# A change to a kernel

A Trainium2 kernel in Tile. Each change is traced through the code before it is run; then its result is given, and at the end why.

## The kernel

This version passes the check below. Parts that the changes do not touch are left out, as marked.

~~~python
# ... lines 1 to 5 stand in the diff
from concourse._compat import with_exitstack
from concourse.masks import make_identity
F32 = mybir.dt.float32
U32 = mybir.dt.uint32
AF = mybir.ActivationFunctionType
ALU = mybir.AluOpType
AX = mybir.AxisListType
PSUM = bass.MemoryType.PSUM
P = 128
D = 256
# ... lines 16 to 21 stand in the diff
LOWEST = -3.0e38
PH, PK, PT = 8, 64, 10
PS = 13
HS = PH * PS
NHI, NLO = 128, 32
# ... lines 27 to 35 stand in the diff
    nc = tc.nc
    B = a["x"].shape[0]
    NT = 2 * B
    CAP = B * S
    serial = [0]
    def T(pool, shape, tag, dt=F32, bufs=None):
        serial[0] += 1
        return pool.tile(shape, dt, tag=tag, name=f"{tag}_{serial[0]}", bufs=bufs)
    def pool(stack, name, bufs=1, space=None):
        kw = {} if space is None else {"space": space}
        return stack.enter_context(tc.tile_pool(name=name, bufs=bufs, **kw))
    cst = pool(ctx, "cst")
    xt = []
    for b in range(B):
        t = T(cst, [P, 2, D], f"x{b}")
        nc.sync.dma_start(t, a["x"][b].rearrange("(t p) d -> p t d", p=P))
        xt.append(t)
    ident = T(cst, [P, P], "ident")
    make_identity(nc, ident)
    colv = T(cst, [P, N_COLV], "colv")
# ... lines 56 to 63 stand in the diff
    nc.vector.memset(eps, EPS)
    mv = T(cst, [P, NT, 2], "mv")
    rstd = T(cst, [P, NT], "rstd")
    def col(c, n=1):
        return colv[:, c : c + n]
    def row(c, n):
        return rowv[:, c : c + n]
    def layernorm_stats(wk):
        for i in range(NT):
            st = T(wk, [P, 6], "bnst")
            nc.vector.bn_stats(st, xt[i // 2][:, i % 2, :])
            nc.vector.bn_aggr(mv[:, i, :], st)
        std = T(wk, [P, NT], "std")
        nc.scalar.activation(std, mv[:, :, 1], AF.Sqrt, bias=eps)
        nc.vector.reciprocal(rstd, std)
    def normalized(wk, b):
        xn = T(wk, [P, 2, D], "xn")
        for t in range(2):
            i = 2 * b + t
            nc.vector.tensor_scalar(
# ... lines 84 to 89 stand in the diff
            for t in range(2):
                nc.tensor.transpose(pt[:, dc, t, :], xn[:, t, dc * P : (dc + 1) * P], ident)
        nc.scalar.copy(dst, pt.rearrange("p c t n -> p c (t n)"))
    def project(o, w, c0, n, rhs, stop=True):
        for dc in range(2):
            nc.tensor.matmul(o, lhsT=w[:, dc, c0 : c0 + n], rhs=rhs[:, dc, :], start=dc == 0, stop=stop and dc == 1)
    def project_rows(o, xT, tok, w, c0, n, bias=None):
        nr = o.shape[0]
        if bias is not None:
            nc.tensor.matmul(o, lhsT=ones[:, 0:nr], rhs=bias, start=True, stop=False)
        for dc in range(2):
# ... lines 101 to 285 stand in the diff
        ps = pool(st, "ps3", 2, PSUM)
        ps2 = pool(st, "big3", 2, PSUM)
        NC = 16
        L = 4
        STEPS = NLO // L
        NA, NB = 2 * PT, (PT - 2) * 3
        def route(u, res):
            b, t = divmod(u, 2)
            xn = T(wk, [P, D], "xn")
            nc.scalar.activation(
                xn, xt[b][:, t, :], AF.Identity, bias=shift[:, u : u + 1], scale=rstd[:, u : u + 1]
            )
            pt = T(ps, [P, 2, P], "t1")
            for dc in range(2):
                nc.tensor.transpose(pt[:, dc, :], xn[:, dc * P : (dc + 1) * P], ident)
            xnT = T(wk, [P, 2, P], "xnT", bufs=5)
            nc.scalar.copy(xnT, pt)
            pq = T(ps2, [P, 4, P], "big")
            for c in range(4):
                project(pq[:, c, :], wq, c * P, P, xnT)
            qT = T(wk, [P, 4, P], "qT")
            for c in range(4):
                nc.scalar.activation(qT[:, c, :], pq[:, c, :], AF.Identity, bias=col(C_PBQ + c))
            sc = T(wk, [P, 2 * PH, PK], "sc", bufs=2)
            for c in range(0, 4, 2):
                pS = T(ps2, [P, 2, 2 * P], "big")
                for k in range(2):
                    nc.tensor.matmul(pS[:, k, :], lhsT=qT[:, c + k, :], rhs=keys12, start=True, stop=True)
                nc.scalar.copy(sc[:, 4 * c : 4 * c + 8, :].rearrange("p (c n) k -> p c (n k)", c=2), pS)
            yield
            v = T(wk, [P, 2 * PH, 16], "v")
            vi = T(wk, [P, 2 * PH, 16], "vi", U32)
            for g in range(2 * PH):
                scratch = T(wk, [P, PK], "scratch", bufs=2)
                nc.vector.max(out=v[:, g, 0:8], in_=sc[:, g, :])
                nc.vector.max_index(out=vi[:, g, 0:8], in_max=v[:, g, 0:8], in_values=sc[:, g, :])
                nc.vector.match_replace(
                    out=scratch, in_to_replace=v[:, g, 0:8], in_values=sc[:, g, :], imm_value=LOWEST
# ... lines 324 to 346 left out
            bv = T(wk, [P, PH, 16], "bv")
# ... lines 348 to 366 left out
            X = T(wk, [P, 3, PH, NA + NB], "X")
# ... lines 368 to 396 left out
        def turned(slots):
            pt = T(ps, [HS, 3, P], "t1")
            for i in range(3):
                nc.tensor.transpose(pt[:, i, :], slots[:, i].rearrange("p h s -> p (h s)"), ident)
            wij = T(wk, [HS, 3, P], "wij", bufs=2)
            nc.scalar.copy(wij, pt)
            return wij
# ... lines 404 to 434 left out
        def dense(acc, xnT, gate, s, held):
            if s < STEPS:
# ... lines 437 to 439 left out
                hg = T(wk, [NHI, L, P], "hg", bufs=4)
                nc.scalar.activation(hg, ph, AF.Gelu)
                nc.gpsimd.tensor_tensor(hg, hg, gate[:, s * L : (s + 1) * L, :], ALU.mult)
                held.append(hg)
            if s >= LAG:
                hg = held.pop(0)
                for i in range(L):
                    l = (s - LAG) * L + i
                    nc.tensor.matmul(acc, lhsT=hg[:, i, :], rhs=w_up[:, l, :], start=l == 0, stop=l == NLO - 1)
        nc.sync.dma_start(out[CAP : CAP + P, :], a["zeros"][0:P, 0:D])
        for r in range(0, NE * CAP, 8 * P):
            nc.sync.dma_start(rows[r : r + 8 * P, :], a["zeros"])
        layernorm_stats(wk)
        shift = T(w3, [P, NT], "shift")
        nc.vector.scalar_tensor_tensor(shift, mv[:, :, 0], -1.0, rstd, ALU.mult, ALU.mult)
        routed = spreading = summing = None
        with tc.manual_schedule(engines={mybir.EngineType.PE}):
            for v in range(NT + 3):
                res = {}
                routing = route(v, res) if v < NT else iter(())
                if spreading is not None:
                    gate = T(wk, [NHI, NLO, P], "gate", bufs=2)
                if summing is not None:
                    acc = T(ps2, [P, D], "acc")
                    held = []
                next(routing, None)
                for s in range(STEPS):
                    if summing is not None:
                        dense(acc, summing[0], summing[1], s, held)
                    if spreading is not None:
                        spread(gate, spreading[1], s)
                    next(routing, None)
                    if s == 2 and routed is not None:
                        wij = turned(routed["slots"])
                for _ in routing:
                    pass
                if summing is not None:
                    for s in range(STEPS, STEPS + LAG):
                        dense(acc, summing[0], summing[1], s, held)
                    b, t = divmod(v - 3, 2)
                    nc.vector.tensor_add(xt[b][:, t, :], xt[b][:, t, :], acc)
# ... lines 481 to 536 stand in the diff
        nc.vector.tensor_reduce(bsum, row(R_SC, 3), AX.X, ALU.add)
        for b in range(B):
            cx = T(wk, [NQ, D], "cx")
            nc.sync.dma_start(cx, a["ctx"][b])
            cT = T(wk, [P, 2, NQ], "cT")
            nc.sync.dma_start(cT, a["ctxT"][b].rearrange("(c p) q -> p c q", p=P))
            qc = T(wk, [P, 2, NQ], "qc")
            for dc in range(2):
                nc.vector.tensor_scalar(
                    qc[:, dc, :], cT[:, dc, :], col(C_WCQ + dc), col(C_WC + dc), ALU.mult, ALU.add
                )
            pr = T(ps, [1, NQ], "row")
            for dc in range(2):
                nc.tensor.matmul(pr, lhsT=col(C_WQ + dc), rhs=cT[:, dc, :], start=dc == 0, stop=dc == 1)
            qrow = T(wk, [1, NQ], "qrow")
            nc.vector.tensor_scalar(qrow, pr, bsum, None, ALU.add)
            xn = normalized(wk, b)
            xcat = T(wk, [P, 8, S], "xcat")
            transposed(ps, xn, xcat[:, 0:2, :])
            nm = T(wk, [P, 2], "nm")
            aT = T(wk, [NQ, 2, P], "aT")
            for t in range(2):
                p_s = T(ps, [P, NQ], "t2")
                project_rows(p_s, xcat, slice(t * P, (t + 1) * P), qc, 0, NQ, qrow)
                nc.vector.tensor_reduce(nm[:, t : t + 1], p_s, AX.X, ALU.max, negate=True)
                e = T(wk, [P, NQ], "e")
                z = T(wk, [P, 1], "z")
                nc.scalar.activation(e, p_s, AF.Exp, bias=nm[:, t : t + 1], accum_out=z)
                nc.vector.reciprocal(z, z)
                nc.vector.tensor_scalar(e, e, z, None, ALU.mult)
                pt = T(ps, [NQ, P], "t1")
                nc.tensor.transpose(pt, e, ident)
                nc.scalar.copy(aT[:, t, :], pt)
            pc = T(ps, [P, 2, S], "t2")
            for dc in range(2):
                nc.tensor.matmul(
                    pc[:, dc, :],
                    lhsT=cx[:, dc * P : (dc + 1) * P],
# ... lines 575 to 590 left out
            pb = T(ps, [P, 2], "row")
# ... lines 592 to 619 left out
    TS = 2 * P
    NTL = 2 * CAP // TS + NE - 1
    with ExitStack() as st:
        w6 = pool(st, "w6")
        ws = pool(st, "ws", 2)
        wk = pool(st, "wk6", 2)
        s6 = st.enter_context(ExitStack())
        ps = pool(s6, "ps6", 2, PSUM)
# ... lines 628 to 631 left out
        def iota(shape, tag, step, base=0, by_row=0):
            t = T(w6, [P, shape], tag)
            nc.gpsimd.iota(
                t, pattern=[[step, shape]], base=base, channel_multiplier=by_row, allow_small_or_imprecise_dtypes=True
# ... lines 636 to 687 left out
        pr = T(ps, [P, 2, NT, NE], "rank", bufs=1)
# ... lines 689 to 780 left out
        for i in range(NT):
            pt = T(ps, [NE, P], "t1")
# ... lines 783 to 792 left out
        ps = pool(st, "ps7", 2, PSUM)
        for j in range(NTL):
# ... lines 795 to 797 left out
            w1 = wt[:, 0 : 2 * FF].rearrange("p (c f) -> p c f", c=2)
# ... lines 799 to 801 left out
            pt = T(ps, [P, 2, 2, P], "t1")
            for h in range(2):
# ... lines 804 to 823 left out
                to = T(wk, [P, 1], f"to{h}", bufs=3)
                nc.vector.scalar_tensor_tensor(
                    to, xg[:, R_TOKEN : R_TOKEN + 1], spare, real[:, j, h : h + 1], ALU.subtract, ALU.mult
                )
                toi = T(wk, [P, 1], f"toi{h}", U32, bufs=3)
                nc.vector.tensor_add(toi, to, spare)
                ids.append(toi)
                share.append(sh)
            xT = T(wk, [P, 2, TS], "xT")
            nc.scalar.copy(xT, pt.rearrange("p c t n -> p c (t n)"))
            hT = T(wk, [P, FF // P, TS], "hT")
            for fc in range(FF // P):
                ph = T(ps, [P, TS], "h")
                project(ph, w1, fc * P, P, xT)
                nc.scalar.activation(hT[:, fc, :], ph, AF.Relu, bias=b1[:, fc : fc + 1])
            for h in range(2):
                y = T(ps, [P, D], "y")
                for fc in range(FF // P):
                    nc.tensor.matmul(
                        y,
                        lhsT=hT[:, fc, h * P : (h + 1) * P],
                        rhs=w2[:, fc, :],
                        start=fc == 0,
                        stop=fc == FF // P - 1,
                    )
                ys = T(wk, [P, D], f"ys{h}", bufs=3)
                nc.vector.tensor_scalar(ys, y, share[h][:, 0:1], None, ALU.mult)
                nc.gpsimd.indirect_dma_start(
                    out=out[:, :],
                    out_offset=bass.IndirectOffsetOnAxis(ap=ids[h], axis=0),
                    in_=ys,
                    in_offset=None,
                    compute_op=ALU.add,
                )
def arrays_of(np, v):
    f = np.float32
    def cols(u):
        return np.asarray(u).reshape(-1, P).T
    def rows(*us):
        return np.concatenate([np.asarray(u).reshape(1, -1) for u in us], axis=1)
# ... lines 864 to 870 stand in the diff
            r = hh * 64 + half * 32
# ... lines 872 to 882 stand in the diff
        "ctx": ctx,
# ... lines 884 to 894 stand in the diff
        "rowv": rows(
# ... lines 896 to 918 stand in the diff
                np.asarray(v["L1_ffn_W1"]).reshape(NE, 2, P, FF).transpose(0, 2, 1, 3).reshape(NE, P, -1),
                np.asarray(v["L1_ffn_b1"]).reshape(NE, FF // P, P).transpose(0, 2, 1),
                np.asarray(v["L1_ffn_W2"]).reshape(NE, FF // P, P, D).transpose(0, 2, 1, 3).reshape(NE, P, -1),
            ],
            axis=2,
        ),
        "m_wr": np.asarray(v["L1_ffn_Wr"]),
        "zeros": np.zeros((8 * P, RW), f),
        "m_b2": np.asarray(v["L1_ffn_b2"]),
    }
    return {n: np.ascontiguousarray(u) for n, u in arrays.items()}
def kernel(**inputs):
    import numpy as np
    import concourse.bacc as bacc
    from concourse.bass_utils import run_bass_kernel_spmd
    arrays = arrays_of(np, inputs)
    nc = bacc.Bacc("TRN2", target_bir_lowering=False, num_devices=1)
    aps = {
        n: nc.dram_tensor(f"in_{n}", u.shape, mybir.dt.from_np(u.dtype), kind="ExternalInput").ap()
        for n, u in arrays.items()
    }
    shape = arrays["x"].shape
    n = shape[0] * shape[1]
    out = nc.dram_tensor("out_y", (n + P, D), F32, kind="ExternalOutput").ap()
    with tile.TileContext(nc) as tc:
        tile_decoder(tc, aps, out)
    r = run_bass_kernel_spmd(nc, [{f"in_{n}": u for n, u in arrays.items()}], core_ids=[0])
    return r.results[0]["out_y"][:n].reshape(shape)
~~~

## The check

Each version is built for the chip and then run in the instruction-level simulator with its race detector on. The run must end, and the outputs must be finite and agree with the reference within bounds. A version can fail by a data race, a semaphore race, a deadlock, NaN or inf, wrong values, a read of memory that it has not written, or a refusal by the build. The simulator fills memory that was never written with NaN and refuses most reads of bytes that still belong to an earlier tile. Tile gives a tile its slot at its first write; tiles of one tag take their slots in the order in which the code first writes them, while other ready work may be reordered; a deadlock over slots is found when the kernel is built.

## Change 1, to the kernel above

~~~diff
--- before.py
+++ after.py
@@ -1,5 +1,6 @@
 import math
 from contextlib import ExitStack
+from itertools import zip_longest
 import concourse.bass as bass
 import concourse.tile as tile
 from concourse import mybir
@@ -16,6 +17,7 @@
 S = 256
 NH = 16
 DH = 16
+HG, HR = 4, 32
 NQ = 120
 EPS = 1e-5
 NEG = -1.0e30
@@ -27,9 +29,9 @@
 NE, FF = 8, 1024
 R_W, R_FIRST, R_TOKEN, RW = 256, 258, 259, 260
 WX = 2 * FF + FF // P + FF // P * D
-C_XBQ, C_XBK, C_PBQ, C_ABQ, C_OCR, C_ABK, C_WCQ, C_WC, C_WQ = 0, 2, 4, 8, 10, 12, 14, 16, 18
+C_XBQ, C_XBK, C_PBQ, C_ABQ, C_OCR, C_ABK, C_XBV, C_ABV, C_WCQ, C_WC, C_WQ = 0, 4, 8, 12, 16, 20, 24, 26, 28, 30, 32
 N_COLV = C_WQ + 2
-R_XBV, R_XBO, R_ABV, R_ABO, R_BL, R_BR, R_SC = 0, 256, 512, 768, 1024, 1280, 1288
+R_XBO, R_ABO, R_BL, R_BR, R_SC = 0, 256, 512, 768, 776
 N_ROWV = R_SC + 3
 @with_exitstack
 def tile_decoder(ctx: ExitStack, tc: tile.TileContext, a: dict, out: bass.AP, last: int = 6):
@@ -56,8 +58,6 @@
     nc.scalar.dma_start(colv, a["colv"])
     rowv = T(cst, [1, N_ROWV], "rowv")
     nc.scalar.dma_start(rowv, a["rowv"])
-    hmask = T(cst, [P, 8], "hmask")
-    nc.scalar.dma_start(hmask, a["hmask"])
     ones = T(cst, [1, P], "ones")
     nc.vector.memset(ones, 1.0)
     eps = T(cst, [P, 1], "eps")
@@ -84,6 +84,17 @@
                 xn[:, t, :], xt[b][:, t, :], mv[:, i, 0:1], rstd[:, i : i + 1], ALU.subtract, ALU.mult
             )
         return xn
+    def fresh(wk, b, group=4):
+        if b % group == 0:
+            ts = range(2 * b, 2 * (b + group))
+            for i in ts:
+                st = T(wk, [P, 6], "bnst")
+                nc.vector.bn_stats(st, xt[i // 2][:, i % 2, :])
+                nc.vector.bn_aggr(mv[:, i, :], st)
+            std = T(wk, [P, 2 * group], "std")
+            nc.scalar.activation(std, mv[:, ts.start : ts.stop, 1], AF.Sqrt, bias=eps)
+            nc.vector.reciprocal(rstd[:, ts.start : ts.stop], std)
+        return normalized(wk, b)
     def transposed(ps, xn, dst):
         pt = T(ps, [P, 2, 2, P], "t1")
         for dc in range(2):
@@ -101,185 +112,320 @@
             nc.tensor.matmul(
                 o, lhsT=xT[:, dc, tok], rhs=w[:, dc, c0 : c0 + n], start=bias is None and dc == 0, stop=dc == 1
             )
-    def by_head(kbd, kT):
-        n = kT.shape[2]
-        for g in range(2):
-            nc.gpsimd.tensor_tensor(
-                kbd[:, g, :, 0:n],
-                kT[:, g, :].unsqueeze(1).to_broadcast([P, 8, n]),
-                hmask.unsqueeze(2).to_broadcast([P, 8, n]),
-                ALU.mult,
-            )
-    def attend(wk, ps, ps2, qT, kbd, vp, keys, masks, w, c_out, bias, b):
-        for qt in range(2):
-            nk = keys(qt)
-            kts = [(k0, min(P, nk - k0)) for k0 in range(0, nk, P)]
-            hs = 8 // len(kts)
-            ncol = P * len(kts)
-            o = T(ps, [P, NH, DH + 1], "t2")
-            for h0 in range(0, NH, hs):
-                sc = T(ps2, [P, hs, ncol], "sc")
-                hb = hs // 2
-                for i in range(2):
-                    g, hg = divmod(h0 + i * hb, 8)
-                    m = masks(qt)
-                    nc.tensor.matmul(
-                        sc[:, i * hb : (i + 1) * hb, 0:nk],
-                        lhsT=qT[:, g, qt * P : (qt + 1) * P],
-                        rhs=kbd[:, g, hg : hg + hb, 0:nk],
-                        start=True,
-                        stop=m is None,
+    def run(stages, n):
+        with tc.manual_schedule(engines={mybir.EngineType.PE}):
+            for v in range(n + len(stages) - 1):
+                going = [stage(v - i) for i, stage in enumerate(stages) if 0 <= v - i < n]
+                held = {}
+                while going:
+                    for g in list(going):
+                        if g in held:
+                            continue
+                        try:
+                            step = next(g)
+                        except StopIteration:
+                            going.remove(g)
+                            continue
+                        if step is not None:
+                            held[g] = step
+                    if held and (len(held) == 2 or len(going) == len(held)):
+                        for pair in zip_longest(*(mms for mms, _ in held.values())):
+                            for mm in pair:
+                                if mm is not None:
+                                    mm()
+                        for _, after in held.values():
+                            after()
+                        held = {}
+    class Attention:
+        def __init__(self, pools, prepare, kts, causal=None, band=None, qbias=None, w=None, brow=None):
+            self.wk, self.ps, self.psa, self.psb = pools
+            self.prepare_, self.kts, self.causal, self.band = prepare, kts, causal, band
+            self.qbias, self.w, self.brow = qbias, w, brow
+            self.c = {}
+        def stages(self):
+            return [self.prepare, self.maxima, self.weigh, self.finish]
+        def prepare(self, b):
+            c = self.c[b] = {}
+            yield from self.prepare_(b, c)
+        def turned(self, dst, src, bias=None):
+            for gp in range(0, HG, 2):
+                pt = T(self.ps, [P, 2, 2, P], "t1")
+                for g in range(2):
+                    for t in range(2):
+                        h = HG * (gp + g)
+                        nc.tensor.transpose(
+                            pt[:, g, t, :], src[:, t, h : h + HG, :].rearrange("p h r -> p (h r)"), ident
+                        )
+                pf = pt.rearrange("p g t n -> p g (t n)")
+                if bias is None:
+                    nc.scalar.copy(dst[:, gp : gp + 2, :], pf)
+                else:
+                    for g in range(2):
+                        nc.scalar.activation(
+                            dst[:, gp + g, :], pf[:, g, :], AF.Identity, bias=bias[:, gp + g : gp + g + 1]
+                        )
+                yield
+        def scores(self, sc, lhs, ls, rhs, rs, g0, ng, rp):
+            def one(r, g):
+                rows_ = slice(HR * (rp + r), HR * (rp + r + 1))
+                nc.tensor.matmul(
+                    sc[0 : ls.stop - ls.start, r, g, 0 : rs.stop - rs.start],
+                    lhsT=lhs[rows_, g0 + g, ls],
+                    rhs=rhs[rows_, g0 + g, rs],
+                    start=True,
+                    stop=True,
+                )
+            return [lambda r=r, g=g: one(r, g) for g in range(ng) for r in range(2)]
+        def maxima(self, b):
+            c, wk = self.c[b], self.wk
+            nc.gpsimd.memset(c["q"][:, :, :, DH : DH + 1], 0.0)
+            if "kT" not in c:
+                c["kT"] = T(wk, [P, HG, S], "kT", bufs=3)
+                yield from self.turned(c["kT"], c["k"])
+            qT = T(wk, [P, HG, S], "qT")
+            yield from self.turned(qT, c["q"], self.qbias)
+            for qt in range(2):
+                qs = slice(qt * P, (qt + 1) * P)
+                nk = sum(kn for k0, kn, q0 in self.kts if q0 < (qt + 1) * P)
+                ng = 4 if nk <= P else 2
+                for g0 in range(0, HG, ng):
+                    for rp in (0, 2):
+                        sc = T(self.psa, [P, 2, ng, 512 // ng], "sa")
+                        mms = self.scores(sc, qT, qs, c["kT"], slice(0, nk), g0, ng, rp)
+                        to = c["q"][:, qt, HG * g0 : HG * (g0 + ng), DH].rearrange("p (g r) -> p r g", r=HG)
+                        to = to[:, rp : rp + 2, :]
+                        def after(sc=sc, to=to, nk=nk, ng=ng):
+                            if self.causal is None:
+                                nc.vector.tensor_reduce(to, sc[:, :, :, 0:nk], AX.X, ALU.max)
+                                return
+                            own = T(wk, [P, 2, ng, P], "own", bufs=1)
+                            for r in range(2):
+                                nc.vector.tensor_tensor(
+                                    own[:, r],
+                                    sc[:, r, :, nk - P : nk],
+                                    self.causal.unsqueeze(1).to_broadcast([P, ng, P]),
+                                    ALU.add,
+                                )
+                            if nk == P:
+                                nc.vector.tensor_reduce(to, own, AX.X, ALU.max)
+                                return
+                            m = T(wk, [P, 2, 2, ng], "m2")
+                            nc.vector.tensor_reduce(m[:, 0], sc[:, :, :, 0 : nk - P], AX.X, ALU.max)
+                            nc.vector.tensor_reduce(m[:, 1], own, AX.X, ALU.max)
+                            nc.vector.tensor_tensor(to, m[:, 0], m[:, 1], ALU.max)
+                        yield mms, after
+        def weigh(self, b):
+            c, wk = self.c[b], self.wk
+            qmT = T(wk, [P, HG, S], "qmT")
+            yield from self.turned(qmT, c["q"], self.qbias)
+            c["pT"] = {}
+            per = max(512 // (S - q0) for k0, kn, q0 in self.kts)
+            for gp in range(0, HG, per):
+                for kt in reversed(range(len(self.kts))):
+                    k0, kn, q0 = self.kts[kt]
+                    nq = S - q0
+                    ng = 512 // nq
+                    for g0 in range(gp, gp + per, ng):
+                        for rp in (2, 0):
+                            sc = T(self.psb, [P, 2, ng, nq], "sb")
+                            mms = self.scores(sc, c["kT"], slice(k0, k0 + kn), qmT, slice(q0, S), g0, ng, rp)
+                            pT = T(wk, [P, 2, ng, nq], "pT", bufs=self.pbufs)
+                            for g in range(ng):
+                                c["pT"][kt, g0 + g, rp] = pT, g
+                            def after(sc=sc, pT=pT, kt=kt, kn=kn, ng=ng):
+                                nc.scalar.activation(pT[0:kn], sc[0:kn], AF.Exp, scale=1.0 / math.sqrt(DH))
+                                if self.causal is not None:
+                                    own = pT[:, :, :, 0:P]
+                                    nc.gpsimd.affine_select(
+                                        own, own, pattern=[[0, 2], [0, ng], [1, P]], compare_op=ALU.is_ge, fill=0.0,
+                                        base=0, channel_multiplier=-1,
+                                    )
+                                if self.band is not None:
+                                    q1, n = self.band[kt]
+                                    for r in range(2):
+                                        own = pT[:, r, :, q1 : q1 + n]
+                                        nc.gpsimd.tensor_tensor(
+                                            own, own, self.bandf[:, kt, 0:n].unsqueeze(1).to_broadcast([P, ng, n]),
+                                            ALU.mult,
+                                        )
+                            yield mms, after
+        def finish(self, b):
+            c, wk, ps = self.c[b], self.wk, self.ps
+            oS = T(wk, [P, HG, S], "oS", bufs=1)
+            for g0 in range(0, HG, 2):
+                oT = T(ps, [P, 2, S], "t2")
+                for g in range(2):
+                    for qt in range(2):
+                        kts = [kt for kt in range(len(self.kts)) if self.kts[kt][2] <= qt * P]
+                        for kt in kts:
+                            k0, kn, q0 = self.kts[kt]
+                            for r in range(HG):
+                                pT, i = c["pT"][kt, g0 + g, r // 2 * 2]
+                                nc.tensor.matmul(
+                                    oT[HR * r : HR * (r + 1), g, qt * P : (qt + 1) * P],
+                                    lhsT=c["v"][0:kn, kt, HG * (g0 + g) + r, :],
+                                    rhs=pT[0:kn, r % 2, i, qt * P - q0 : (qt + 1) * P - q0],
+                                    start=kt == kts[0],
+                                    stop=kt == kts[-1],
+                                )
+                    yield
+                nc.scalar.copy(oS[:, g0 : g0 + 2, :], oT)
+                yield
+            for t in range(2):
+                ts = slice(t * P, (t + 1) * P)
+                o = T(ps, [P, NH, HR], "t2")
+                for g in range(HG):
+                    nc.tensor.transpose(
+                        o[:, HG * g : HG * (g + 1), :].rearrange("p h r -> p (h r)"), oS[:, g, ts], ident
                     )
-                    if m is not None:
-                        k0, add = m
-                        n = add.shape[1]
-                        nc.tensor.matmul(
-                            sc[:, i * hb : (i + 1) * hb, k0 : k0 + n],
-                            lhsT=ident,
-                            rhs=add.unsqueeze(1).to_broadcast([P, hb, n]),
-                            start=False,
-                            stop=True,
-                        )
-                mx = T(wk, [P, hs], "mx")
-                nc.vector.tensor_reduce(mx, sc[:, :, 0:nk], AX.X, ALU.max)
-                pr = T(wk, [P, hs, ncol], "pr")
-                nc.vector.tensor_tensor(
-                    pr[:, :, 0:nk], sc[:, :, 0:nk], mx.unsqueeze(2).to_broadcast([P, hs, nk]), ALU.subtract
-                )
-                nc.scalar.activation(pr[:, :, 0:nk], pr[:, :, 0:nk], AF.Exp, scale=1.0 / math.sqrt(DH))
-                blocks = [(h, j, k0, kn) for h in range(hs) for j, (k0, kn) in enumerate(kts)]
-                for q0 in range(0, len(blocks), 4):
-                    pt = T(ps, [P, 4, P], "t1")
-                    kp = kts[0][1]
-                    for i, (h, j, k0, kn) in enumerate(blocks[q0 : q0 + 4]):
-                        nc.tensor.transpose(pt[0:kn, i, :], pr[:, h, k0 : k0 + kn], ident)
-                    pT = T(wk, [P, 4, P], "pT")
-                    (nc.scalar.copy if q0 else nc.vector.tensor_copy)(pT[0:kp], pt[0:kp])
-                    for i, (h, j, k0, kn) in enumerate(blocks[q0 : q0 + 4]):
-                        nc.tensor.matmul(
-                            o[:, h0 + h, :],
-                            lhsT=pT[0:kn, i, :],
-                            rhs=vp[0:kn, j, h0 + h, :],
-                            start=j == 0,
-                            stop=j == len(kts) - 1,
-                        )
-            rs = T(wk, [P, NH], "rs")
-            nc.vector.reciprocal(rs, o[:, :, DH])
-            ao = T(wk, [P, NH, DH], "ao")
-            nc.vector.tensor_tensor(ao, o[:, :, 0:DH], rs.unsqueeze(2).to_broadcast([P, NH, DH]), ALU.mult)
-            aof = ao.rearrange("p h d -> p (h d)")
-            pt = T(ps, [P, 2, P], "t1")
-            for c in range(2):
-                nc.tensor.transpose(pt[:, c, :], aof[:, c * P : (c + 1) * P], ident)
-            aoT = T(wk, [P, 2, P], "aoT")
-            nc.scalar.copy(aoT, pt)
-            y = T(ps, [P, D], "t2")
-            project_rows(y, aoT, slice(0, P), w, c_out, D, bias)
-            nc.vector.tensor_add(xt[b][:, qt, :], xt[b][:, qt, :], y)
-    def value_tiles(wk, kts):
-        vps = []
-        for i in range(2):
-            vp = T(wk, [P, kts, NH, DH + 1], f"vp{i}")
-            nc.vector.memset(vp, 1.0)
-            vps.append(vp)
-        return vps
+                rs = T(wk, [P, NH], "rs")
+                nc.vector.reciprocal(rs, o[:, :, DH])
+                ao = T(wk, [P, NH, DH], "ao")
+                nc.vector.tensor_tensor(ao, o[:, :, 0:DH], rs.unsqueeze(2).to_broadcast([P, NH, DH]), ALU.mult)
+                c["ao", t] = ao
+                yield
+            for t in range(2):
+                aof = c["ao", t].rearrange("p h d -> p (h d)")
+                pt = T(ps, [P, 2, P], "t2")
+                for k in range(2):
+                    nc.tensor.transpose(pt[:, k, :], aof[:, k * P : (k + 1) * P], ident)
+                aoT = T(wk, [P, 2, P], "aoT")
+                nc.scalar.copy(aoT, pt)
+                c["aoT", t] = aoT
+                yield
+            for t in range(2):
+                y = T(ps, [P, D], "t2")
+                project_rows(y, c["aoT", t], slice(0, P), self.w, 0, D, self.brow)
+                nc.vector.tensor_add(xt[b][:, t, :], xt[b][:, t, :], y)
+                yield
+            del self.c[b]
+    def ringed(pool_, shape, tag, n, value):
+        ring = []
+        for i in range(n):
+            t = T(pool_, shape, f"{tag}{i}")
+            nc.gpsimd.memset(t, value)
+            ring.append(t)
+        return ring
+    def folded(st_pool, ps, w, bv, bo):
+        pb = T(ps, [1, D], "t1")
+        for c in range(2):
+            nc.tensor.matmul(pb, lhsT=col(bv + c), rhs=w[:, c, :], start=c == 0, stop=c == 1)
+        r = T(st_pool, [1, D], "brow")
+        nc.vector.tensor_add(r, pb, row(bo, D))
+        return r
     def done():
         for b in range(B):
             nc.sync.dma_start(out[b * S : (b + 1) * S, :].rearrange("(t p) d -> p t d", p=P), xt[b])
     rows = T(pool(ctx, "dr", 1, bass.MemoryType.DRAM), [NE * CAP, RW], "rows")
-    s3w = ctx.enter_context(ExitStack())
-    pw = pool(s3w, "pw")
-    w_dn = T(pw, [P, 2, NLO, NHI], "w_dn")
-    w_up = T(pw, [P, NLO, D], "w_up")
     with ExitStack() as st:
         w1 = pool(st, "w1")
-        wa = T(w1, [P, 2, 5 * D], "wa")
+        wa = T(w1, [P, 2, 3 * D], "wa")
         nc.sync.dma_start(wa, a["l0a_w"].rearrange("(c p) e -> p c e", p=P))
         wo = T(w1, [P, 2, D], "wo")
         nc.sync.dma_start(wo, a["l0a_wo"].rearrange("(c p) e -> p c e", p=P))
-        rope = T(w1, [P, 2, S], "rope")
+        rope = T(w1, [P, 2, 3, DH // 2], "rope")
         nc.scalar.dma_start(rope, a["rope"])
         causal = T(w1, [P, P], "causal")
         nc.scalar.dma_start(causal, a["causal"])
-        wx = T(w1, [P, 2, 4 * D], "wx")
+        wx = T(w1, [P, 2, 5 * D], "wx")
         nc.sync.dma_start(wx, a["l0x_w"].rearrange("(c p) e -> p c e", p=P))
-        vps = value_tiles(w1, 2)
-        for dc in range(2):
-            nc.sync.dma_start(w_dn[:, dc], a["p_dn"][dc * P : (dc + 1) * P])
-        nc.sync.dma_start(w_up, a["p_up"])
+        ks = ringed(w1, [P, 2, NH, HR], "k", 2, 0.0)
+        for t in ks:
+            nc.vector.memset(t[:, :, :, DH : DH + 1], -1.0)
+        qs = ringed(w1, [P, 2, NH, HR], "q", 3, 0.0)
+        vs = ringed(w1, [P, 2, NH, HR], "v", 4, 1.0)
         wk = pool(st, "wk1", 2)
         ps = pool(st, "ps1", 2, PSUM)
-        ps2 = pool(st, "sc1", 2, PSUM)
-        layernorm_stats(wk)
-        for b in range(B):
+        ps2 = pool(st, "sc1", 1, PSUM)
+        pools = (wk, ps, ps2, ps2)
+        half = DH // 2
+        def self_prepare(b, c):
             xnT = T(wk, [P, 2, S], "xnT")
-            transposed(ps, normalized(wk, b), xnT)
-            heads = []
-            for which in range(2):
-                hT = T(wk, [P, 2, S], "kT" if which == 0 else "qT")
-                for g in range(2):
-                    pp = T(ps, [P, 2, S], "t2")
-                    for sw in range(2):
-                        project(pp[:, sw, :], wa, (2 * which + sw) * D + g * P, P, xnT)
-                    rt = T(wk, [P, 2, S], "rt")
-                    nc.vector.tensor_tensor(rt, pp, rope, ALU.mult)
-                    nc.gpsimd.tensor_tensor(hT[:, g, :], rt[:, 0, :], rt[:, 1, :], ALU.add)
-                heads.append(hT)
-            kT, qT = heads
-            kbd = T(wk, [P, 2, 8, S], "kbd")
-            by_head(kbd, kT)
-            vp = vps[b % 2]
-            pv = T(ps, [P, 2, D], "t2")
-            for t in range(2):
-                project_rows(pv[:, t, :], xnT, slice(t * P, (t + 1) * P), wa, 4 * D, D)
-            for t in range(2):
-                nc.scalar.copy(vp[:, t, :, 0:DH], pv[:, t, :].rearrange("p (h d) -> p h d", h=NH))
-            attend(
-                wk, ps, ps2, qT, kbd, vp,
-                keys=lambda qt: (qt + 1) * P,
-                masks=lambda qt: (qt * P, causal),
-                w=wo, c_out=0, bias=None, b=b,
-            )
-        if last == 1:
-            return done()
-        layernorm_stats(wk)
-        for b in range(B):
+            transposed(ps, fresh(wk, b), xnT)
+            yield
+            k, q, v = c["k"], c["q"], c["v"] = ks[b % 2], qs[b % 3], vs[b % 4]
+            for t in range(2):
+                ts = slice(t * P, (t + 1) * P)
+                pp = T(ps, [P, 2 * NH, 2, half], "t1")
+                project_rows(pp.rearrange("p h s d -> p (h s d)"), xnT, ts, wa, 0, 2 * D)
+                ra = T(wk, [P, 2 * NH, 2, half], "ra", bufs=1)
+                rb = T(wk, [P, 2 * NH, 2, half], "rb", bufs=1)
+                nc.vector.tensor_tensor(
+                    ra.rearrange("p h s d -> p (h s) d"),
+                    pp.rearrange("p h s d -> p (h s) d"),
+                    rope[:, t, 0:1, :].to_broadcast([P, 4 * NH, half]),
+                    ALU.mult,
+                )
+                for s in range(2):
+                    nc.vector.tensor_tensor(
+                        rb[:, :, s, :],
+                        pp[:, :, 1 - s, :],
+                        rope[:, t, 1 + s : 2 + s, :].to_broadcast([P, 2 * NH, half]),
+                        ALU.mult,
+                    )
+                for i, to in enumerate((k, q)):
+                    hs = slice(i * NH, (i + 1) * NH)
+                    nc.gpsimd.tensor_tensor(
+                        to[:, t, :, 0:DH],
+                        ra[:, hs].rearrange("p h s d -> p h (s d)"),
+                        rb[:, hs].rearrange("p h s d -> p h (s d)"),
+                        ALU.add,
+                    )
+                yield
+            pv = T(ps, [P, 2, D], "t1")
+            for t in range(2):
+                project_rows(pv[:, t, :], xnT, slice(t * P, (t + 1) * P), wa, 2 * D, D)
+            nc.scalar.copy(v[:, :, :, 0:DH], pv.rearrange("p t (h d) -> p t h d", h=NH))
+            yield
+        def cross_prepare(b, c):
             cT = T(wk, [P, 2, NQ], "cT")
             nc.sync.dma_start(cT, a["ctxT"][b].rearrange("(c p) q -> p c q", p=P))
-            pk = T(ps, [P, 2, P], "t2")
-            kT = T(wk, [P, 2, NQ], "kTx")
-            for g in range(2):
+            xnT = T(wk, [P, 2, S], "xnT")
+            transposed(ps, fresh(wk, b), xnT)
+            yield
+            q, v = c["q"], c["v"] = qs[(b + B) % 3], vs[(b + B) % 4]
+            pq = T(ps, [P, 2, D], "t1")
+            for t in range(2):
+                project_rows(pq[:, t, :], xnT, slice(t * P, (t + 1) * P), wx, 0, D)
+            nc.scalar.copy(q[:, :, :, 0:DH], pq.rearrange("p t (h d) -> p t h d", h=NH))
+            yield
+            pk = T(ps, [P, HG, P], "t1")
+            c["kT"] = T(wk, [P, HG, S], "kT", bufs=3)
+            for g in range(HG):
                 project(pk[:, g, 0:NQ], wx, D + g * P, P, cT)
-            for g in range(2):
-                nc.scalar.activation(kT[:, g, :], pk[:, g, 0:NQ], AF.Identity, bias=col(C_XBK + g))
-            kbd = T(wk, [P, 2, 8, S], "kbd")
-            by_head(kbd, kT)
-            pv = T(ps, [P, D], "t2")
-            project_rows(pv[0:NQ], cT, slice(0, NQ), wx, 2 * D, D, row(R_XBV, D))
-            vp = vps[b % 2]
-            nc.scalar.copy(vp[0:NQ, 0, :, 0:DH], pv[0:NQ].rearrange("p (h d) -> p h d", h=NH))
-            xnT = T(wk, [P, 2, S], "xnT")
-            transposed(ps, normalized(wk, b), xnT)
-            pq = T(ps, [P, 2, S], "t2")
-            qT = T(wk, [P, 2, S], "qT")
-            for g in range(2):
-                project(pq[:, g, :], wx, g * P, P, xnT)
-            for g in range(2):
-                nc.scalar.activation(qT[:, g, :], pq[:, g, :], AF.Identity, bias=col(C_XBQ + g))
-            attend(
-                wk, ps, ps2, qT, kbd, vp,
-                keys=lambda qt: NQ,
-                masks=lambda qt: None,
-                w=wx, c_out=3 * D, bias=row(R_XBO, D), b=b,
-            )
+            for g in range(HG):
+                nc.scalar.activation(c["kT"][:, g, 0:NQ], pk[:, g, 0:NQ], AF.Identity, bias=col(C_XBK + g))
+            yield
+            pv = T(ps, [P, D], "t1")
+            project_rows(pv[0:NQ], cT, slice(0, NQ), wx, 3 * D, D)
+            nc.scalar.copy(v[0:NQ, 0, :, 0:DH], pv[0:NQ].rearrange("p (h d) -> p h d", h=NH))
+            yield
+        wxo = wx[:, :, 4 * D : 5 * D]
+        layers = [
+            Attention(pools, self_prepare, [(0, P, 0), (P, P, P)], causal=causal, w=wo),
+            Attention(
+                pools, cross_prepare, [(0, NQ, 0)], qbias=col(C_XBQ, HG), w=wxo,
+                brow=folded(w1, ps, wxo, C_XBV, R_XBO),
+            ),
+        ]
+        for layer in layers:
+            layer.pbufs = 10
+        def both(i):
+            return lambda v: layers[v // B].stages()[i](v % B)
+        run([both(i) for i in range(4)], 2 * B)
     if last == 2:
         return done()
     with ExitStack() as st:
         w3 = pool(st, "w3")
+        w_dn = T(w3, [P, 2, NLO, NHI], "w_dn")
+        w_up = T(w3, [P, NLO, D], "w_up")
         wq = T(w3, [P, 2, PH * PK], "wq")
         nc.sync.dma_start(wq, a["p_wq"].rearrange("(c p) e -> p c e", p=P))
         keys12 = T(w3, [P, 2 * P], "keys12")
         nc.sync.dma_start(keys12, a["p_keys"])
+        for dc in range(2):
+            nc.sync.dma_start(w_dn[:, dc], a["p_dn"][dc * P : (dc + 1) * P])
+        nc.sync.dma_start(w_up, a["p_up"])
         iota = T(w3, [P, PK], "iota")
         nc.gpsimd.iota(iota, pattern=[[1, PK]], base=0, channel_multiplier=0, allow_small_or_imprecise_dtypes=True)
         wk = pool(st, "wk3", 1)
@@ -481,56 +627,61 @@
                 summing = (spreading[0], gate) if spreading is not None else None
                 spreading = (routed["xnT"], wij) if routed is not None else None
                 routed = res if v < NT else None
-    s3w.close()
     if last == 3:
         return done()
     with ExitStack() as st:
         w4 = pool(st, "w4")
-        wa = T(w4, [P, 2, 4 * D], "wa")
-        nc.sync.dma_start(wa, a["l1a_w"].rearrange("(c p) e -> p c e", p=P))
-        band = T(w4, [P, 2, S], "band")
-        nc.scalar.dma_start(band, a["band"])
         wl = T(w4, [P, 8, D], "wl")
         nc.sync.dma_start(wl, a["l1x_w"].rearrange("(c p) e -> p c e", p=P))
-        qb = T(w4, [P, 2], "qb")
-        nc.vector.tensor_add(qb, col(C_ABQ, 2), col(C_OCR, 2))
-        vps = value_tiles(w4, 2)
-        wk = pool(st, "wk4", 2)
         s4 = st.enter_context(ExitStack())
+        w5 = pool(s4, "w5")
+        wa = T(w5, [P, 2, 5 * D], "wa")
+        nc.sync.dma_start(wa, a["l1a_w"].rearrange("(c p) e -> p c e", p=P))
+        NBD = P + 2
+        bandf = T(w5, [P, 2, NBD], "bandf")
+        nc.scalar.dma_start(bandf, a["band"])
+        nc.scalar.activation(bandf, bandf, AF.Exp)
+        qb = T(w5, [P, HG], "qb")
+        nc.vector.tensor_add(qb, col(C_ABQ, HG), col(C_OCR, HG))
+        qs = ringed(w5, [P, 2, NH, HR], "q", 3, 0.0)
+        vs = ringed(w5, [P, 2, NH, HR], "v", 4, 1.0)
+        wk = pool(s4, "wk4", 2)
         ps = pool(s4, "ps4", 2, PSUM)
-        ps2 = pool(s4, "sc4", 2, PSUM)
-        layernorm_stats(wk)
-        for b in range(B):
+        ps2 = pool(s4, "sc4", 1, PSUM)
+        def band_prepare(b, c):
             xnT = T(wk, [P, 2, S], "xnT")
-            transposed(ps, normalized(wk, b), xnT)
-            heads = []
-            for which in range(2):
-                hT = T(wk, [P, 2, S], "kT" if which else "qT")
-                pp = T(ps, [P, 2, S], "t2")
+            transposed(ps, fresh(wk, b), xnT)
+            yield
+            q, v = c["q"], c["v"] = qs[b % 3], vs[b % 4]
+            pq = T(ps, [P, 2, D], "t1")
+            for t in range(2):
+                project_rows(pq[:, t, :], xnT, slice(t * P, (t + 1) * P), wa, 0, D)
+            nc.scalar.copy(q[:, :, :, 0:DH], pq.rearrange("p t (h d) -> p t h d", h=NH))
+            yield
+            c["kT"] = T(wk, [P, HG, S], "kT", bufs=3)
+            for g0 in range(0, HG, 2):
+                pk = T(ps, [P, 2, S], "t1")
                 for g in range(2):
-                    project(pp[:, g, :], wa, which * D + g * P, P, xnT)
+                    project(pk[:, g, :], wa, D + (g0 + g) * P, P, xnT)
                 for g in range(2):
-                    bias = col(C_ABK + g) if which else qb[:, g : g + 1]
-                    nc.scalar.activation(hT[:, g, :], pp[:, g, :], AF.Identity, bias=bias)
-                heads.append(hT)
-            qT, kT = heads
-            kbd = T(wk, [P, 2, 8, S], "kbd")
-            by_head(kbd, kT)
-            vp = vps[b % 2]
-            pv = T(ps, [P, 2, D], "t2")
-            for t in range(2):
-                project_rows(pv[:, t, :], xnT, slice(t * P, (t + 1) * P), wa, 2 * D, D, row(R_ABV, D))
-            for t in range(2):
-                nc.scalar.copy(vp[:, t, :, 0:DH], pv[:, t, :].rearrange("p (h d) -> p h d", h=NH))
-            attend(
-                wk, ps, ps2, qT, kbd, vp,
-                keys=lambda qt: S,
-                masks=lambda qt: (0, band[:, 0, 0 : P + 2]) if qt == 0 else (P - 2, band[:, 1, P - 2 : S]),
-                w=wa, c_out=3 * D, bias=row(R_ABO, D), b=b,
-            )
+                    nc.scalar.activation(c["kT"][:, g0 + g, :], pk[:, g, :], AF.Identity, bias=col(C_ABK + g0 + g))
+                yield
+            pv = T(ps, [P, 2, D], "t1")
+            for t in range(2):
+                project_rows(pv[:, t, :], xnT, slice(t * P, (t + 1) * P), wa, 3 * D, D)
+            nc.scalar.copy(v[:, :, :, 0:DH], pv.rearrange("p t (h d) -> p t h d", h=NH))
+            yield
+        wao = wa[:, :, 4 * D : 5 * D]
+        layer = Attention(
+            (wk, ps, ps2, ps2), band_prepare, [(0, P, 0), (P, P, 0)], band=((0, NBD), (P - 2, NBD)), qbias=qb, w=wao,
+            brow=folded(w5, ps, wao, C_ABV, R_ABO),
+        )
+        layer.bandf, layer.pbufs = bandf, 14
+        run(layer.stages(), B)
         s4.close()
         if last == 4:
             return done()
+        wk = pool(st, "wk5", 2)
         ps = pool(st, "ps5", 2, PSUM)
         layernorm_stats(wk)
         bsum = T(w4, [1, 1], "bsum")
@@ -864,7 +1015,16 @@
     x, ctx = np.asarray(v["x"]), np.asarray(v["ctx_1024"])
     w = np.asarray(v["L0_attn_W_KQV"]).T
     k, q, val = w[:, 0:D], w[:, D : 2 * D], w[:, 2 * D : 3 * D]
-    swap = np.arange(D) ^ 1
+    order = np.arange(D).reshape(NH, DH // 2, 2).transpose(0, 2, 1).reshape(-1)
+    def by_rows(u, behind=0.0):
+        u = np.asarray(u)
+        r = np.zeros((*u.shape[:-1], NH, HR), f)
+        r[..., 0:DH] = u.reshape(*u.shape[:-1], NH, DH)
+        r[..., DH] = behind
+        return r.reshape(*u.shape[:-1], NH * HR)
+    def qkvo(layer):
+        w = [np.asarray(v[f"{layer}_W{n}"]).T for n in "qkvo"]
+        return np.concatenate([w[0], by_rows(w[1]), w[2], w[3]], axis=1)
     keys = np.zeros((P, 2 * P), f)
     for hh in range(2):
         for half, name in enumerate(("L0_ffn_K1", "L0_ffn_K2")):
@@ -872,11 +1032,11 @@
             keys[r : r + 32, 2 * r : 2 * r + PK] = np.asarray(v[name]).T
     inv = (f(1.0) / f(10000.0) ** (np.arange(0, DH, 2, dtype=f) / f(DH))).astype(f)
     freqs = np.arange(S, dtype=f)[:, None] * inv[None, :]
-    of = (np.arange(P) % DH) // 2
-    sign = np.where(np.arange(P) % 2 == 0, f(-1.0), f(1.0))[:, None]
-    rope = np.stack([np.cos(freqs).T[of], sign * np.sin(freqs).T[of]], axis=1).astype(f)
+    rope = np.stack([np.cos(freqs), -np.sin(freqs), np.sin(freqs)], axis=1).astype(f)
+    rope = rope.reshape(2, P, 3, DH // 2).transpose(1, 0, 2, 3)
     near = np.abs(np.arange(S)[:, None] - np.arange(S)[None, :]) <= 2
-    band = np.where(near, f(0.1) * f(4.0), f(0.0)).astype(f).reshape(2, P, S).transpose(1, 0, 2)
+    band = np.where(near, f(0.1), f(0.0)).astype(f)
+    band = np.stack([band[0:P, 0 : P + 2], band[P:S, P - 2 : S]], axis=1)
     tri = np.arange(P)[None, :] > np.arange(P)[:, None]
     arrays = {
         "x": x,
@@ -884,11 +1044,16 @@
         "ctxT": ctx.transpose(0, 2, 1),
         "colv": np.concatenate(
             [
-                cols(v[n])
-                for n in (
-                    "L0_xattn_bq", "L0_xattn_bk", "L0_ffn_bq", "L1_attn_bq", "L1_attn_ocr_bias", "L1_attn_bk",
-                    "L1_xattn_w_cq", "L1_xattn_w_c", "L1_xattn_w_q",
-                )
+                cols(by_rows(v["L0_xattn_bq"])),
+                cols(by_rows(v["L0_xattn_bk"], -1.0)),
+                cols(v["L0_ffn_bq"]),
+                cols(by_rows(v["L1_attn_bq"])),
+                cols(by_rows(v["L1_attn_ocr_bias"])),
+                cols(by_rows(v["L1_attn_bk"], -1.0)),
+                *(
+                    cols(v[n])
+                    for n in ("L0_xattn_bv", "L1_attn_bv", "L1_xattn_w_cq", "L1_xattn_w_c", "L1_xattn_w_q")
+                ),
             ],
             axis=1,
         ),
@@ -896,23 +1061,22 @@
             *(
                 v[n]
                 for n in (
-                    "L0_xattn_bv", "L0_xattn_bo", "L1_attn_bv", "L1_attn_bo", "L1_xattn_b_l", "L1_ffn_br",
+                    "L0_xattn_bo", "L1_attn_bo", "L1_xattn_b_l", "L1_ffn_br",
                     "L1_xattn_b_cq", "L1_xattn_b_c", "L1_xattn_b_q",
                 )
             )
         ),
-        "hmask": (np.arange(P)[:, None] // DH == np.arange(8)[None, :]).astype(f),
         "rope": rope,
         "causal": np.where(tri, f(NEG), f(0.0)).astype(f),
         "band": band,
-        "l0a_w": np.concatenate([k, k[:, swap], q, q[:, swap], val], axis=1),
+        "l0a_w": np.concatenate([k[:, order], q[:, order], val], axis=1),
         "l0a_wo": np.asarray(v["L0_attn_W_O"]).T,
-        "l0x_w": np.concatenate([np.asarray(v[f"L0_xattn_W{n}"]).T for n in "qkvo"], axis=1),
+        "l0x_w": qkvo("L0_xattn"),
         "p_wq": np.asarray(v["L0_ffn_Wq"]),
         "p_keys": keys,
         "p_dn": np.asarray(v["L0_ffn_W_down"])[: NHI * NLO].reshape(2, 32, 2, NLO, D).transpose(4, 3, 0, 2, 1).reshape(D, NLO, NHI),
         "p_up": np.asarray(v["L0_ffn_W_up"])[: NHI * NLO].reshape(2, 32, 2, NLO, D).transpose(0, 2, 1, 3, 4).reshape(NHI, NLO, D),
-        "l1a_w": np.concatenate([np.asarray(v[f"L1_attn_W{n}"]).T for n in "qkvo"], axis=1),
+        "l1a_w": qkvo("L1_attn"),
         "l1x_w": np.asarray(v["L1_xattn_W_l"]).T,
         "m_w": np.concatenate(
             [
~~~

### Trace

1. The hunks in order.
- Imports and constants: `zip_longest`, `HG, HR = 4, 32`, and new `C_*` and `R_*` offsets.
- Constants pool: `hmask` and its DMA go.
- `fresh`: statistics for four batches at a time, into slices of `mv` and `rstd`.
- `by_head`, `attend` and `value_tiles` become `run`, `Attention`, `ringed` and `folded`. PSUM tags are `t1`, `t2`, `sa`, `sb`; SBUF tags include `kT` (3), `pT` (10 or 14), `qT`, `qmT`, `oS`, `own`, `ao`, `aoT`.
- Layer 0: self and cross attention in one four-stage pipeline, rings `k` (2), `q` (3), `v` (4); `w_dn`, `w_up` move to `w3`.
- Layer 1: the band becomes a factor `bandf`; pools move to `s4`; `wk5` is added.
- Host arrays: `order`, `by_rows`, `qkvo`, `rope`, `band`, `colv`, `rowv`.

2. Host offsets. The `colv` parts have widths 4,4,4,4,4,4,2,2,2,2,2, so they start at 0,4,8,12,16,20,24,26,28,30,32 and end at 34; these equal the `C_*` values and `N_COLV`. `rowv` is 256,256,256,8,3, starting at 0,256,512,768,776, as `R_*` says. `qkvo` gives 256+512+256+256 = 1280 = 5*D columns: q at 0, k at D, v at 3*D, o at 4*D, as the calls use. `by_rows` needs a last axis of 256; for `L1_attn_ocr_bias` that shape is not printed.

3. Rope. `order` places the 8 even elements of each head, then the 8 odd. `rb[:, :, 0]` takes the odd half times entry 1, `-np.sin`; `rb[:, :, 1]` takes the even half times `+sin`. This is the old `sign` with `swap`. The columns are k then q, so `hs` splits 32 heads correctly. `pp` is 512 fp32, one bank.

4. PSUM space. `t1` and `t2` are at most 512 fp32, one bank, two slots each: 4 banks. `sa` is `[P, 2, ng, 512 // ng]` = 1024 fp32, 2 banks, one slot. `sb` is `[P, 2, ng, nq]` with `ng = 512 // nq`, 2 banks, one slot. The sum is 8, exactly the limit.

5. Row tiles. `scores` contracts partitions `HR * (rp + r)` onward, four row groups. Do two row groups meet in one bank, which the Trainium skill's PSUM page calls a collision? Index `r` has stride 512 fp32, one bank, so rp+0 writes the first bank of the tile and rp+1 the second. The other held stage uses a different tile. When `rp` changes, a new tile is taken in the single slot, so the old reader must finish first. No bank sees two row groups at once.

6. Column tiles in `finish`. Output `oT[HR * r : ...]` puts each r in its own quadrant. For one (g, qt) the order is kt outer, r inner: start at kt0 for r=0..3, then accumulation at kt1. The skill's PSUM page says `first_mm` clears bits per bank and quadrant; within a quadrant no other start comes between kt0 and kt1. The next group starts after the previous one is complete. Closed.

7. The maximum trick. `maxima` sets `q[..., DH]` to 0, transposes q, forms scores and writes the maximum to `q[..., DH]`. `k[..., DH]` is -1 (memset in self, bias -1 through `by_rows` elsewhere), so `weigh` gets score minus maximum. Columns 17..31 are zero in q and k. Head index `HG*(g0+g)+rp+r` matches the view `p (g r) -> p r g`.

8. Causal case. qt=0: nk=128, ng=4, and `own` covers everything. qt=1: nk=256, ng=2, `own` is columns 128..255 and `m` joins both halves. In `weigh`, partitions are keys; `affine_select` keeps q - key >= 0 in the first 128 queries of each kt (q0=0 or 128). kt1 is needed only for queries 128 and up, and `finish` takes it only when q0 <= qt*P. Masked scores reach Exp unmasked, so could an inf arise? That needs a raw score about 350 above the allowed maximum; nothing printed suggests such sizes.

9. Cross case. Keys are 0..119: `kT[:, g, 0:NQ]` is written and `slice(0, 120)` read; `sc[0:120]` is written and `sc[0:kn]` read; `pT[0:kn]` likewise; `v[0:kn, 0]` is written or ringed. No unwritten row is read. The value bias is folded as bv·Wo + bo, valid as the weights sum to 1.

10. Rings. At step v the stages hold items v, v-1, v-2, v-3. `q` is last read in `weigh` (v-2): 3 suffice. `v` is read in `finish` (v-3): 4 suffice. `k` is read in `maxima`: 2 suffice. Cross uses `b + B`, so the numbering continues. `kT` is live from `prepare` to `weigh` in cross: items v, v-1, v-2, three slots. At v=B, `maxima(B-1)` writes its `kT` in pass 1, `prepare(B)` in pass 3, and `weigh(B-2)` holds the third.

11. Can `pT` slots deadlock with PE order fixed? Self has 2 tiles for kt1 and 4 for kt0: 6 per item. `finish(b)` emits its last `oT` matmul on its fifth step. In self, `maxima` spends four passes in `turned`, so `weigh`'s first score is flushed at the end of pass 5, after that step. In the switch to cross, `maxima` has two `turned` passes: flushes run from pass 3, one per pass. Six old tiles leave four slots; the fifth new tile comes in pass 7, after `finish` pass 5. Band: 8 old of 14 leave six; the seventh new tile comes in pass 9. No PE instruction that frees a slot stands behind one that waits for it.

12. Does `run` end? A lone held step is flushed once `len(going) == len(held)`; exhausted generators are removed. `t1` is evacuated before each yield. `oT` crosses yields, but `t2` is used only by `finish`. `ao` and `aoT` have two tiles alive with two slots.

13. `fresh` in cross. `prepare(0)` at v=B reads xt of batches 0..3, updated by self `finish` at steps 3..6. At group b=4 it needs batches up to 7, finished by step 10, before B+4 if B >= 7. With B=4 batches 1..3 would be stale. B comes from the input and is not printed; group=4 needs a multiple of 4, and the `rank` tile of 16*NT fp32 fits one bank to B=16. B of 8 or 16 is safe; this point stays open.

14. Band. The old addition was 0.4 before the scale 1/4, now factor exp(0.1) or 1. kt0 covers queries 0..129, kt1 126..255, each 130 wide, matching the host slices; the pattern is symmetric. The product runs on GpSimd over SBUF only.

15. Space in layer 0 at B=16: constants about 37 KiB, `w1` about 57 KiB, `wk1` about 95 KiB (`pT` 40), near 189 of 208 KiB. Layer 1 is near 185. Moving `w_dn` and `w_up` into `w3` leaves phase 3's demand as it was. Operands: every VectorE instruction has at most one PSUM input, and GpSimd touches none.

16. Forecast. No certain fault appears. The riskiest access is the two row groups in `sa` and `sb`, closed by the bank-wide stride of `r`; next is `fresh` reading xt early, closed for B >= 8. The kernel is expected to pass.

Verdict before the run: it passes the check (chance of passing: 77 in 100).

### Result

The version passed the check. It also gave the right result on a Trainium2 chip.

## Why change 1 passed

A near version produced NaN or inf:

~~~text
NonfiniteError: dt.float32@sb_4545_38458_set:[[1024, 128], [1, 1024]]_acted has 19575 nonfinite elements, 14.934539794921875%
~~~

From that version to this one:

~~~diff
--- before.py
+++ after.py
@@ -146,6 +146,6 @@
             return [self.prepare, self.maxima, self.weigh, self.finish]
         def prepare(self, b):
-            self.c[b] = {}
-            yield from self.prepare_(b, self.c[b])
+            c = self.c[b] = {}
+            yield from self.prepare_(b, c)
         def turned(self, dst, src, bias=None):
             for gp in range(0, HG, 2):
@@ -179,4 +179,5 @@
         def maxima(self, b):
             c, wk = self.c[b], self.wk
+            nc.gpsimd.memset(c["q"][:, :, :, DH : DH + 1], 0.0)
             if "kT" not in c:
                 c["kT"] = T(wk, [P, HG, S], "kT", bufs=3)
~~~

Each `q` ring tile serves several batches: `qs = ringed(w1, [P, 2, NH, HR], "q", 3, 0.0)` clears column `DH` once, and `prepare` rewrites only `0:DH`. `maxima` needs 0 there, because `k[..., DH]` is -1 and it leaves its maximum in that column for `weigh` to subtract. The line that holds is `nc.gpsimd.memset(c["q"][:, :, :, DH : DH + 1], 0.0)`, traced before `turned` reads q.

The near version lacks it. From the fourth batch, a slot brings an old value m_old. `maxima` then stores m - m_old, and `weigh` passes s - m + m_old to Exp instead of s - m, which is at most 0 for an allowed key. With scale 1/4, fp32 Exp overflows above about 355.

The message names a tile of tag `sb`, the scores that `weigh` hands to Exp, with a `[128, 1024]` activation result: 19575 of 131072 elements, 14.93 per cent. `pT`, 2*4*128 or 2*2*256, is the printed activation output of that size, so the place is Exp into `pT`. All 128 partitions rule out the cross layer, where `kn` is 120; the batch is not named, nor which of the other two layers. The other hunk, `c = self.c[b] = {}`, changes nothing in effect. The rule comes from the code: a value kept in a reused buffer must be reset before it is used as zero.

The trace in hindsight. Step 11 is false in one count. In the switch to cross, `maxima` has only four score steps, flushed in passes 3 to 6. The fifth new `pT` tile is then held alone from pass 7 and flushed only when `finish` ends, in pass 13. Its conclusion stands, since that is later still. Step 7 comes nearest to the fault of the near version: it says `maxima` sets `q[..., DH]` to 0 and follows the subtraction, but does not say that the three-slot ring makes the reset necessary. Step 10 counts slot lifetimes only, and step 16 ranks row groups first, so the risk shown by the near version was only half argued.

Step 13 rested on an unprinted B, and step 8 on unprinted score sizes. The pass settles both for the tested input: statistics were not harmfully stale, and masked scores did not overflow Exp. The near version's overflow does not decide step 8's doubt: there s - m + m_old likely exceeded 355, which says nothing of s - m alone. Other inputs are not run.

To carry over. When a change keeps a per-batch value in a spare column of a ring buffer initialised once, check that the column is reset on every reuse before the pass that assumes its initial value.
